# Graph attention layer with edge-type bias, output projection, residual and layer norm

A Trainium2 kernel in raw Bass, and a series of changes to it. Each change is traced through the code, then its result is given.

The sync engine streams 56 weight tiles through a four-slot ring; the scalar engine splits each into a high part, the vector and GpSimd engines compute the low part, and the tensor engine multiplies with both. During the first 24 tiles, a six-trip loop also builds the edge table: for each group of 1024 edges the vector engine writes one-hot matrices, the tensor engine runs `gather` into `bank[0]` and `scatter` into `bank[1]`, and the vector engine adds the result to `table`. The table becomes `mask`, which is added to the scores of eight head pairs before softmax, value products, projection and layer norm. Every engine runs its own instruction stream, and only counting semaphores order one engine against another. Several buffers share bytes: `node_hot`, `edge_hot` and `x_raw` lie in `v2`, `keyb` lies in `probs`, and `srcb` lies in `res`.

## The inputs

The reference program's inputs, by name, type and shape:

~~~text
x: float32 [384, 1024]
src: int32 [6144]
dst: int32 [6144]
edge_type_5: int32 [6144]
L0_gnn_edge_type_weights: float32 [4]
L0_gnn_wq: float32 [1024, 1024]
L0_gnn_bq: float32 [1024]
L0_gnn_wk: float32 [1024, 1024]
L0_gnn_bk: float32 [1024]
L0_gnn_wv: float32 [1024, 1024]
L0_gnn_bv: float32 [1024]
L0_gnn_wiq: float32 [1024, 1024]
L0_gnn_biq: float32 [1024]
L0_gnn_wik: float32 [1024, 1024]
L0_gnn_bik: float32 [1024]
L0_gnn_wiv: float32 [1024, 1024]
L0_gnn_biv: float32 [1024]
L0_gnn_wo: float32 [1024, 1024]
L0_gnn_bo: float32 [1024]
~~~

## The kernel

This version passes the check below.

~~~python
from contextlib import ExitStack
import concourse.bass as bass
import numpy as np
from concourse import mybir
F32 = mybir.dt.float32
F32R = mybir.dt.float32r
BF16 = mybir.dt.bfloat16
FP16 = mybir.dt.float16
I32 = mybir.dt.int32
ACT = mybir.ActivationFunctionType
ALU = mybir.AluOpType
AX_X = mybir.AxisListType.X
ds = bass.ds
P = 128
N = 384
NT = N // P
F = 1024
KT = F // P
HEADS = 16
D = F // HEADS
PAIRS = HEADS // 2
HALF = 512
ETYPES = 4
LN_EPS = 1e-5
E = 6144
CHUNKS = E // P
GC = 8
GROUPS = CHUNKS // GC
GE = GC * P
PACK = 8
DH = N // PACK
RING = 4
L1_TILES = 3 * KT
IV_TILE = L1_TILES
PAIR_TILE = IV_TILE + KT
WO_TILE = PAIR_TILE + 2 * PAIRS
TILES = WO_TILE + KT
LEAD = 2
POOL_COLS = 448
NEG = -3.0e38
SCALE = 1.0 / 8.0
BITS = slice(0, DH)
CODES = slice(DH, 2 * DH)
def gnn_layer(nc, x_t, x_rows, weights, bias_cols, bias_rows, edge_weights, edge_cols, edge_rows,
              key_rows, src_rows, out):
    with ExitStack() as ctx:
        def sb(name, shape, dt):
            return ctx.enter_context(nc.sbuf_tensor(name, shape, dt))
        def sem(name):
            return ctx.enter_context(nc.semaphore(name))
        x_hi, x_lo = sb("x_hi", [P, KT, N], F32R), sb("x_lo", [P, KT, N], F32R)
        att_hi, att_lo = x_hi, x_lo
        h_hi, h_lo = sb("h_hi", [P, L1_TILES, N], F32R), sb("h_lo", [P, L1_TILES, N], F32R)
        V0 = 2 * KT
        qk_hi, qk_lo = h_hi[:, V0:V0 + 4, :], h_lo[:, V0:V0 + 4, :]
        pt_hi, pt_lo = h_hi[:, V0 + 4:V0 + 7, :], h_lo[:, V0 + 4:V0 + 7, :]
        w_raw = sb("w_raw", [P, RING, F], F32)
        w_hi, w_lo = sb("w_hi", [P, RING, F], F32R), sb("w_lo", [P, RING, F], F32R)
        v2 = sb("v2", [P, NT, F], F32)
        vp_hi, vp_lo = sb("vp_hi", [P, 2, NT, 3 * D], F32R), sb("vp_lo", [P, 2, NT, 3 * D], F32R)
        probs = sb("probs", [P, 2 * NT, N], F32)
        mask = sb("mask", [P, NT, N], F32)
        ident = sb("ident", [P, P], F32)
        res = sb("res", [P, NT, F], F32)
        row = sb("row", [P, F], F32)
        bcol = sb("bcol", [P, L1_TILES + 2 * PAIRS], F32)
        neg_max, row_sum, row_inv = (sb(n, [P, 2 * NT], F32) for n in ("neg_max", "row_sum", "row_inv"))
        stats = sb("stats", [P, NT, 12], F32)
        mean_var = sb("mean_var", [P, NT, 2], F32)
        std = sb("std", [P, NT], F32)
        rstd = sb("rstd", [P, NT], F32)
        v2_flat = v2[:, :, :].rearrange("p a b -> p (a b)")
        def x_raw(s):
            return v2_flat[:, 2 * N * s:2 * N * (s + 1)].rearrange("p (k n) -> p k n", k=2)
        v2_16 = v2_flat.bitcast(BF16)
        node_hot = v2_16[:, 0:NT * GE].rearrange("p (t e) -> p t e", t=NT)
        edge_hot = v2_16[:, NT * GE:2 * NT * GE].rearrange("p (c s) -> p c s", c=GC)
        keyb = probs[:, :, :].rearrange("p a b -> p (a b)")[:, 0:2 * GE].rearrange("p (s e) -> p s e", s=2)
        res_flat = res[:, :, :].rearrange("p a b -> p (a b)")
        srcb = res_flat[:, 0:GE].bitcast(FP16).rearrange("p (s e) -> p s e", s=2)
        later = res_flat[:, GE:GE + GE // 2].bitcast(BF16)
        sel, picked = (res_flat[:, GE + GE // 2 + i * N:GE + GE // 2 + (i + 1) * N].rearrange("p (c d) -> p c d", c=GC)
                       for i in range(2))
        ec = sb("ec", [P, 3, CHUNKS], I32)
        er = sb("er", [CHUNKS, 2, P], I32)
        er_key = sb("er_key", [CHUNKS, P], F32)
        er_src = sb("er_src", [CHUNKS, P], FP16)
        srcf, dstf, key = (sb(n, [P, CHUNKS], F32) for n in ("srcf", "dstf", "key"))
        dhi, dlo3, bit, one_i, code_i, packed_i = (
            sb(n, [P, CHUNKS], I32) for n in ("dhi", "dlo3", "bit", "one_i", "code_i", "packed_i"))
        dlo = sb("dlo", [P, CHUNKS], I32)
        four = sb("four", [P, CHUNKS], F32)
        bitf, codef = sb("bitf", [P, CHUNKS], F32), sb("codef", [P, CHUNKS], F32)
        iota_i = sb("iota_i", [P, N], I32)
        iota_h = sb("iota_h", [P, N], FP16)
        unread = res_flat[:, 3 * GE - 3 * GE // 4:3 * GE].bitcast(mybir.dt.uint8).rearrange("p (s e) -> p s e", s=3)
        node_i = sb("node_i", [P, NT], I32)
        node_f = sb("node_f", [P, NT], F32)
        mov = sb("mov", [P, GC, 2 * DH], BF16)
        table = sb("table", [P, NT, 2 * DH], F32)
        table_bits = sb("table_bits", [P, NT, DH], BF16)
        n_later = sb("n_later", [P, GC], F32)
        occ, occ_i, hit = sb("occ", [P, GC], F32), sb("occ_i", [P, GC], I32), sb("hit", [P, GC], I32)
        lose, win_bit, win_code = (sb(n, [P, GC], F32) for n in ("lose", "win_bit", "win_code"))
        ew, ew_abs, ew_exp, ew_ln, ew_pos, soft = (
            sb(n, [P, ETYPES], F32) for n in ("ew", "ew_abs", "ew_exp", "ew_ln", "ew_pos", "soft"))
        tab_i = sb("tab_i", [P, NT, DH], I32)
        ident4 = sb("ident4", [P, P], F32)
        diag = picked.rearrange("p c d -> p (c d)").rearrange("p (t n) -> p t n", t=NT)
        field = probs[:, 0:NT, :].bitcast(I32).rearrange("p t (d r) -> p t d r", r=PACK)
        pick1 = probs[:, 0:NT, :]
        codes = probs[:, NT:2 * NT, :]
        bank = [ctx.enter_context(nc.psum_tensor(f"bank{i}", [P, HALF], F32)) for i in range(8)]
        acc = bank[6:8]
        gather_ps = bank[0][:, 0:GC * DH].rearrange("p (c d) -> p c d", c=GC)
        scatter_ps = bank[1][:, 0:NT * 2 * DH].rearrange("p (t d) -> p t d", t=NT)
        def v_pair(a):
            return v2[:, :, ds(a * P, P)].rearrange("p n (h d) -> p n h d", h=2)
        def v_split(vp, par):
            return vp[:, par, :, :].rearrange("p n (z d) -> p n z d", z=3)[:, :, 0:3:2, :]
        def y_bank(n, h):
            return bank[6 + h] if n == 0 else bank[2 * (n - 1) + h]
        raw_loaded = [sem(f"raw_loaded{s}") for s in range(RING)]
        x_loaded = [sem(f"x_loaded{s}") for s in range(4)]
        small_loaded = sem("small_loaded")
        edges_loaded = sem("edges_loaded")
        scratch_stored = sem("scratch_stored")
        rows_loaded = sem("rows_loaded")
        res_loaded = sem("res_loaded")
        bo_loaded = sem("bo_loaded")
        x_hi_done, x_lo_done = sem("x_hi_done"), sem("x_lo_done")
        w_hi_done, w_lo_dve, w_lo_pool = sem("w_hi_done"), sem("w_lo_dve"), sem("w_lo_pool")
        tile_done = sem("tile_done")
        acc_hi = sem("acc_hi")
        acc_free = sem("acc_free")
        consts = sem("consts")
        edge_prep = sem("edge_prep")
        at_ready, a_ready, mov_ready, table_ready = (
            sem(n) for n in ("at_ready", "a_ready", "mov_ready", "table_ready"))
        gathered, scattered = sem("gathered"), sem("scattered")
        soft_a, soft_b, soft_pos = sem("soft_a"), sem("soft_b"), sem("soft_pos")
        mask_built = sem("mask_built")
        v2_acc, v2_ready = sem("v2_acc"), sem("v2_ready")
        vp_hi_done, vp_lo_done = sem("vp_hi_done"), sem("vp_lo_done")
        scores_seen = sem("scores_seen")
        scores_ready, masked, exp_done, probs_ready = (
            sem(n) for n in ("scores_ready", "masked", "exp_done", "probs_ready"))
        pt_ready, pt_hi_done, pt_lo_done, pv_done = (
            sem(n) for n in ("pt_ready", "pt_hi_done", "pt_lo_done", "pv_done"))
        att_hi_done, att_lo_done = sem("att_hi_done"), sem("att_lo_done")
        res_ready = sem("res_ready")
        y_ready, var_ready, std_ready, out_ready = (
            sem(n) for n in ("y_ready", "var_ready", "std_ready", "out_ready"))
        stored = sem("stored")
        dve_step = sem("dve_step")
        act_step = sem("act_step")
        pool_step = sem("pool_step")
        block = ctx.enter_context(nc.Block())
        @block.sync
        def _(sp):
            for s in range(4):
                sp.dma_start(x_raw(s), x_t[:, 2 * s:2 * s + 2, :]).then_inc(x_loaded[s], 16)
                sp.dma_start(w_raw[:, s, :], weights[s, :, :]).then_inc(raw_loaded[s], 16)
            def load_tile(t, s):
                sp.wait_ge(w_hi_done, t - RING + 1)
                sp.wait_ge(w_lo_dve, t - RING + 1)
                sp.wait_ge(w_lo_pool, t - RING + 1)
                sp.dma_start(w_raw[:, s, :], weights[ds(t, 1), :, :].rearrange("a p n -> (a p) n"))\
                  .then_inc(raw_loaded[s], 16)
            def load_rows(g, slot):
                sp.dma_start(keyb[:, slot, :], key_rows[ds(g, 1), :].to_broadcast([P, GE]))\
                  .then_inc(rows_loaded, 16)
                sp.dma_start(srcb[:, slot, :], src_rows[ds(g, 1), :].to_broadcast([P, GE]))\
                  .then_inc(rows_loaded, 16)
            sp.wait_ge(edge_prep, 1)
            sp.dma_start(key_rows.rearrange("g (c e) -> (g c) e", e=P), er_key[:, :]).then_inc(scratch_stored, 16)
            sp.dma_start(src_rows.rearrange("g (c e) -> (g c) e", e=P), er_src[:, :]).then_inc(scratch_stored, 16)
            sp.wait_ge(scratch_stored, 32)
            load_rows(0, 0)
            with sp.Fori(0, GROUPS - 1) as g:
                sp.wait_ge(rows_loaded, 32 * g + 32)
                sp.wait_ge(a_ready, g)
                load_rows(g + 1, ds((g + 1) % 2, 1))
                for s in range(RING):
                    load_tile(4 * g + (RING + s), s)
            with sp.Fori(GROUPS - 1, TILES // RING - 1) as g:
                for s in range(RING):
                    load_tile(4 * g + (RING + s), s)
            for n in range(NT):
                sp.wait_ge(out_ready, n + 1)
                sp.dma_start(out[n * P:(n + 1) * P, :], res[:, n, :]).then_inc(stored, 16)
            sp.wait_ge(stored, 16 * NT)
        @block.gpsimd
        def _(pool):
            nc.gpsimd.iota(iota_i[:, :], pattern=[[1, N]], base=0, channel_multiplier=0).then_inc(consts, 1)
            nc.gpsimd.iota(node_i[:, :], pattern=[[P, NT]], base=0, channel_multiplier=1).then_inc(consts, 1)
            nc.gpsimd.memset(later[:, :], 1.0).then_inc(pool_step, 1)
            nc.gpsimd.memset(ident[:, :], 0.0).then_inc(pool_step, 1)
            pool.wait_ge(pool_step, 2)
            nc.gpsimd.affine_select(out=later[:, :], in_=later[:, :], compare_op=ALU.is_gt, fill=0.0, base=0,
                                    pattern=[[1, GE]], channel_multiplier=-1).then_inc(consts, 1)
            nc.gpsimd.affine_select(out=ident[:, :], in_=ident[:, :], compare_op=ALU.not_equal, fill=1.0, base=0,
                                    pattern=[[1, P]], channel_multiplier=-1).then_inc(consts, 1)
            def low_part(t, s):
                pool.wait_ge(w_hi_done, t + 1)
                nc.gpsimd.tensor_tensor(w_lo[:, s, 0:POOL_COLS], w_raw[:, s, 0:POOL_COLS],
                                        w_hi[:, s, 0:POOL_COLS].bitcast(F32), ALU.subtract)\
                    .then_inc(w_lo_pool, 1)
            with pool.Fori(0, 10) as g:
                for s in range(RING):
                    low_part(RING * g + s, s)
            pool.wait_ge(res_loaded, 16)
            pool.wait_ge(bo_loaded, 16)
            for n in range(NT):
                nc.gpsimd.tensor_tensor(res[:, n, :], res[:, n, :], row[:, :], ALU.add).then_inc(res_ready, 1)
            with pool.Fori(10, TILES // RING) as g:
                for s in range(RING):
                    low_part(RING * g + s, s)
        @block.scalar
        def _(act):
            act.dma_start(er[:, :, :], edge_rows).then_inc(edges_loaded, 16)
            act.dma_start(ec[:, :, :], edge_cols).then_inc(edges_loaded, 16)
            act.dma_start(ew[:, :], edge_weights.to_broadcast([P, ETYPES])).then_inc(small_loaded, 16)
            act.dma_start(bcol[:, :], bias_cols).then_inc(small_loaded, 16)
            act.dma_start(row[:, :], bias_rows[0:1, :].to_broadcast([P, F])).then_inc(small_loaded, 16)
            def high_part(t, s, raws):
                act.wait_ge(raw_loaded[s], 16 * raws)
                nc.scalar.activation(w_hi[:, s, :], w_raw[:, s, :], ACT.Copy).then_inc(w_hi_done, 1)
            def split(t, s, raws):
                act.wait_ge(tile_done, t - RING + 1)
                high_part(t, s, raws)
            for s in range(4):
                if s < LEAD:
                    high_part(s, s, 1)
                act.wait_ge(x_loaded[s], 16)
                nc.scalar.activation(x_hi[:, 2 * s:2 * s + 2, :], x_raw(s), ACT.Copy).then_inc(x_hi_done, 1)
            act.wait_ge(small_loaded, 48)
            with act.Fori(0, L1_TILES // RING) as g:
                for s in range(RING):
                    t = RING * g + s
                    high_part(t + LEAD, (s + LEAD) % RING, g + 1 + (s + LEAD) // RING)
                    act.wait_ge(tile_done, t + 1)
                    nc.scalar.activation(h_hi[:, ds(t, 1), :].rearrange("p a n -> p (a n)"), acc[s % 2][:, 0:N],
                                         ACT.Identity, bias=bcol[:, ds(t, 1)]).then_inc(acc_hi, 1)
            nc.scalar.activation(ew_abs[:, :], ew[:, :], ACT.Abs).then_inc(act_step, 1)
            act.wait_ge(act_step, 1)
            nc.scalar.activation(ew_exp[:, :], ew_abs[:, :], ACT.Exp, scale=-1.0).then_inc(act_step, 1)
            act.wait_ge(act_step, 2)
            nc.scalar.activation(ew_ln[:, :], ew_exp[:, :], ACT.Ln, bias=1.0).then_inc(soft_a, 1)
            for t in range(IV_TILE, PAIR_TILE):
                split(t + LEAD, (t + LEAD) % RING, (t + LEAD) // RING + 1)
            def evacuate(t, u, slot, which):
                act.wait_ge(tile_done, t + 1)
                nc.scalar.activation(qk_hi[:, 2 * slot + which, :], acc[which][:, 0:N], ACT.Identity,
                                     bias=bcol[:, ds(u, 1)]).then_inc(acc_hi, 1)
            def att_high(a):
                act.wait_ge(pv_done, 2 * NT * (a + 1))
                nc.scalar.activation(att_hi[:, ds(a, 1), :].rearrange("p a n -> p (a n)"), bank[5][:, 0:N],
                                     ACT.Copy).then_inc(att_hi_done, 1)
            def v_high(a, par):
                nc.scalar.activation(v_split(vp_hi, par), v_pair(a), ACT.Copy).then_inc(vp_hi_done, 1)
            def exps(a):
                for i in range(2 * NT):
                    act.wait_ge(masked, 2 * NT * a + (i + 1))
                    nc.scalar.activation(probs[:, i, :], probs[:, i, :], ACT.Exp, bias=neg_max[:, i:i + 1],
                                         scale=-1.0, accum_out=row_sum[:, i:i + 1]).then_inc(exp_done, 1)
            def pt_high(a):
                for g in range(2 * NT):
                    act.wait_ge(pt_ready, 2 * NT * a + (g + 1))
                    if g >= NT:
                        act.wait_ge(pv_done, 2 * NT * a + (g - NT + 1))
                    nc.scalar.activation(pt_hi[:, g % 3, :], bank[3 + g % 2][:, 0:N], ACT.Copy)\
                        .then_inc(pt_hi_done, 1)
            def step(j, par, first=0, more_tiles=True):
                t = PAIR_TILE + 2 * j
                a = j - 1
                s0 = (2 * par + LEAD) % RING
                raws = (t + LEAD) // RING + 1 if isinstance(j, int) else None
                if raws is None:
                    raws = first
                if not (isinstance(j, int) and j < 2):
                    att_high(a - 1)
                split(t + LEAD, s0, raws)
                if not (isinstance(j, int) and j < 1):
                    if isinstance(j, int) and a == 0:
                        act.wait_ge(v2_ready, 2 * NT)
                        act.dma_start(res[:, :, :], x_rows).then_inc(res_loaded, 16)
                        act.dma_start(row[:, :], bias_rows[1:2, :].to_broadcast([P, F])).then_inc(bo_loaded, 16)
                    v_high(a, 1 - par)
                    exps(a)
                if more_tiles:
                    evacuate(t, L1_TILES + 2 * j, par, 0)
                split(t + LEAD + 1, s0 + 1, raws)
                if not (isinstance(j, int) and j < 1):
                    pt_high(a)
                if more_tiles:
                    evacuate(t + 1, L1_TILES + 1 + 2 * j, par, 1)
            step(0, 0)
            step(1, 1)
            with act.Fori(1, PAIRS // 2) as jj:
                step(2 * jj, 0, first=jj + (PAIR_TILE + LEAD) // RING + 1)
                step(2 * jj + 1, 1, first=jj + (PAIR_TILE + 2 + LEAD) // RING + 1)
            step(PAIRS, 0, more_tiles=False)
            att_high(PAIRS - 1)
            for t in range(WO_TILE + RING, TILES):
                split(t, t % RING, t // RING + 1)
            for n in range(NT):
                act.wait_ge(var_ready, n + 1)
                nc.scalar.activation(std[:, n:n + 1], mean_var[:, n, 1:2], ACT.Sqrt, bias=LN_EPS)\
                    .then_inc(std_ready, 1)
        @block.vector
        def _(dve):
            steps = [0, 0]
            def then_settle(ins):
                steps[1] += 1
                ins.then_inc(dve_step, 1)
                dve.wait_ge(dve_step, steps[0] + steps[1])
            def new_part(before):
                steps[0], steps[1] = before, 0
            nc.vector.memset(vp_hi[:, :, :, D:2 * D].bitcast(F32), 0.0)
            nc.vector.memset(vp_lo[:, :, :, D:2 * D].bitcast(F32), 0.0).then_inc(acc_free, 2)
            nc.vector.memset(table[:, :, :], 0.0)
            nc.vector.memset(one_i[:, :], 1)
            nc.vector.memset(table_bits[:, :, :], 0.0).then_inc(table_ready, 1)
            dve.wait_ge(edges_loaded, 32)
            then_settle(nc.vector.tensor_copy(er_src[:, :], er[:, 0, :]))
            nc.vector.scalar_tensor_tensor(out=er_key[:, :], in0=er[:, 0, :], scalar=float(N), in1=er[:, 1, :],
                                           op0=ALU.mult, op1=ALU.add).then_inc(edge_prep, 1)
            def low_part(t, s):
                dve.wait_ge(w_hi_done, t + 1)
                nc.vector.tensor_tensor(w_lo[:, s, POOL_COLS:F], w_raw[:, s, POOL_COLS:F],
                                        w_hi[:, s, POOL_COLS:F].bitcast(F32), ALU.subtract)\
                    .then_inc(w_lo_dve, 1)
            for s in range(4):
                if s < LEAD:
                    low_part(s, s)
                dve.wait_ge(x_hi_done, s + 1)
                nc.vector.tensor_tensor(x_lo[:, 2 * s:2 * s + 2, :], x_raw(s),
                                        x_hi[:, 2 * s:2 * s + 2, :].bitcast(F32), ALU.subtract)\
                    .then_inc(x_lo_done, 1)
            src_i, dst_i, typ_i = ec[:, 0, :], ec[:, 1, :], ec[:, 2, :]
            nc.vector.tensor_copy(srcf[:, :], src_i)
            nc.vector.scalar_tensor_tensor(out=key[:, :], in0=src_i, scalar=float(N), in1=dst_i,
                                           op0=ALU.mult, op1=ALU.add)
            nc.vector.tensor_scalar(dhi[:, :], dst_i, 3, None, ALU.logical_shift_right)
            nc.vector.tensor_scalar(four[:, :], typ_i, 0.0, float(ETYPES), ALU.is_equal, ALU.mult)
            then_settle(nc.vector.tensor_scalar(dlo[:, :], dst_i, PACK - 1, None, ALU.bitwise_and))
            nc.vector.tensor_tensor(bit[:, :], one_i[:, :], dlo[:, :], ALU.logical_shift_left)
            nc.vector.tensor_tensor(code_i[:, :], four[:, :], typ_i, ALU.add)
            then_settle(nc.vector.tensor_scalar(dlo3[:, :], dlo[:, :], 3.0, None, ALU.mult))
            then_settle(nc.vector.tensor_tensor(packed_i[:, :], code_i[:, :], dlo3[:, :], ALU.logical_shift_left))
            nc.vector.tensor_copy(bitf[:, :], bit[:, :])
            nc.vector.tensor_copy(codef[:, :], packed_i[:, :])
            dve.wait_ge(consts, 4)
            nc.vector.tensor_copy(iota_h[:, :], iota_i[:, :])
            then_settle(nc.vector.tensor_copy(node_f[:, :], node_i[:, :]))
            def one_hots_by_node(g, slot):
                dve.wait_ge(rows_loaded, 32 * g + 32)
                dve.wait_ge(gathered, g)
                for t in range(NT):
                    ins = nc.vector.tensor_scalar(node_hot[:, t, :], srcb[:, slot, :].rearrange("p a e -> p (a e)"),
                                                  node_f[:, t:t + 1], None, ALU.is_equal)
                ins.then_inc(at_ready, 1)
                nc.vector.tensor_tensor(sel[:, :, :], iota_i[:, None, 0:DH].to_broadcast([P, GC, DH]),
                                        dhi[:, ds(GC * g, GC)].unsqueeze(2).to_broadcast([P, GC, DH]),
                                        ALU.is_equal)
            def count_later(g, slot, chunks):
                for c in chunks:
                    n = GE - P * c
                    dve.wait_ge(dve_step, steps[0] + steps[1] - 2)
                    steps[1] += 1
                    nc.vector.scalar_tensor_tensor(
                        out=unread[:, c % 3, 0:n], in0=keyb[:, slot, P * c:GE].rearrange("p a e -> p (a e)"),
                        scalar=key[:, ds(GC * g + c, 1)], in1=later[:, 0:n],
                        op0=ALU.is_equal, op1=ALU.mult, accum_out=n_later[:, c:c + 1]).then_inc(dve_step, 1)
            def one_hots_by_edge(g):
                dve.wait_ge(scattered, g)
                for c in range(GC):
                    ins = nc.vector.tensor_scalar(edge_hot[:, c, :], iota_h[:, :], srcf[:, ds(GC * g + c, 1)], None,
                                                  ALU.is_equal)
                ins.then_inc(a_ready, 1)
            def choose(g):
                mine = ds(GC * g, GC)
                dve.wait_ge(gathered, g + 1)
                then_settle(nc.vector.tensor_tensor(picked[:, :, :], gather_ps, sel[:, :, :], ALU.mult))
                then_settle(nc.vector.reduce_sum(occ[:, :], picked[:, :, :], axis=AX_X))
                then_settle(nc.vector.tensor_copy(occ_i[:, :], occ[:, :]))
                then_settle(nc.vector.tensor_tensor(hit[:, :], occ_i[:, :], bit[:, mine], ALU.bitwise_and))
                then_settle(nc.vector.tensor_tensor(lose[:, :], hit[:, :], n_later[:, :], ALU.add))
                nc.vector.scalar_tensor_tensor(out=win_bit[:, :], in0=lose[:, :], scalar=0.0, in1=bitf[:, mine],
                                               op0=ALU.is_equal, op1=ALU.mult)
                then_settle(nc.vector.scalar_tensor_tensor(out=win_code[:, :], in0=lose[:, :], scalar=0.0,
                                                           in1=codef[:, mine], op0=ALU.is_equal, op1=ALU.mult))
                nc.vector.tensor_tensor(mov[:, :, BITS], sel[:, :, :],
                                        win_bit[:, :].unsqueeze(2).to_broadcast([P, GC, DH]), ALU.mult)
                nc.vector.tensor_tensor(mov[:, :, CODES], sel[:, :, :],
                                        win_code[:, :].unsqueeze(2).to_broadcast([P, GC, DH]), ALU.mult)\
                    .then_inc(mov_ready, 1)
            def add_to_table(g):
                dve.wait_ge(scattered, g + 1)
                then_settle(nc.vector.tensor_tensor(table[:, :, :], scatter_ps, table[:, :, :], ALU.add))
                nc.vector.tensor_copy(table_bits[:, :, :], table[:, :, BITS]).then_inc(table_ready, 1)
            def evacuate(t, s):
                dve.wait_ge(acc_hi, t + 1)
                nc.vector.scalar_tensor_tensor(
                    out=h_lo[:, ds(t, 1), :].rearrange("p a n -> p (a n)"), in0=acc[s % 2][:, 0:N],
                    scalar=bcol[:, ds(t, 1)],
                    in1=h_hi[:, ds(t, 1), :].rearrange("p a n -> p (a n)").bitcast(F32),
                    op0=ALU.add, op1=ALU.subtract).then_inc(acc_free, 1)
            dve.wait_ge(small_loaded, 48)
            before = steps[1]
            STEPS_PER_GROUP = 7 + GC
            with dve.Fori(0, GROUPS) as g:
                new_part(STEPS_PER_GROUP * g + before)
                t = RING * g
                slot = ds(g % 2, 1)
                low_part(t + LEAD, 2)
                one_hots_by_node(g, slot)
                count_later(g, slot, range(0, 3))
                evacuate(t, 0)
                low_part(t + LEAD + 1, 3)
                count_later(g, slot, range(3, GC))
                one_hots_by_edge(g)
                evacuate(t + 1, 1)
                low_part(t + LEAD + 2, 0)
                choose(g)
                evacuate(t + 2, 2)
                low_part(t + LEAD + 3, 1)
                add_to_table(g)
                evacuate(t + 3, 3)
                assert steps[1] == STEPS_PER_GROUP
            new_part(STEPS_PER_GROUP * GROUPS + before)
            def lows(t):
                low_part(t + LEAD, (t + LEAD) % RING)
            lows(IV_TILE)
            then_settle(nc.vector.tensor_copy(tab_i[:, :, :], table[:, :, CODES]))
            for r in range(PACK):
                ins = nc.vector.tensor_scalar(field[:, :, :, r], tab_i[:, :, :], 3 * r, PACK - 1,
                                              ALU.logical_shift_right, ALU.bitwise_and)
            then_settle(ins)
            lows(IV_TILE + 1)
            then_settle(nc.vector.tensor_copy(codes, field[:, :, :, :].rearrange("p t d r -> p t (d r)")))
            then_settle(nc.vector.tensor_scalar(ident4[:, :], ident[:, :], float(ETYPES), None, ALU.mult))
            for t in range(NT):
                ins = nc.vector.scalar_tensor_tensor(out=diag[:, t, :], in0=codes[:, t, t * P:(t + 1) * P],
                                                     scalar=0.0, in1=ident4[:, :], op0=ALU.is_equal,
                                                     op1=ALU.mult)
            then_settle(ins)
            for t in range(NT):
                block_t = codes[:, t, t * P:(t + 1) * P]
                ins = nc.vector.tensor_tensor(block_t, block_t, diag[:, t, :], ALU.add)
            then_settle(ins)
            lows(IV_TILE + 2)
            then_settle(nc.vector.tensor_scalar(ew_pos[:, :], ew[:, :], 0.0, None, ALU.max))
            dve.wait_ge(soft_a, 1)
            then_settle(nc.vector.tensor_tensor(soft[:, :], ew_ln[:, :], ew_pos[:, :], ALU.add))
            then_settle(nc.vector.tensor_scalar(soft[:, :], soft[:, :], 1.0 / SCALE, None, ALU.mult))
            then_settle(nc.vector.tensor_scalar(mask[:, :, :], codes, 0.0, NEG, ALU.is_equal, ALU.mult))
            for c in range(ETYPES):
                then_settle(nc.vector.tensor_scalar(pick1, codes, float(c + 1), soft[:, c:c + 1],
                                                    ALU.is_equal, ALU.mult))
                then_settle(nc.vector.tensor_tensor(mask[:, :, :], mask[:, :, :], pick1, ALU.add))
                lows(IV_TILE + 3 + c)
            lows(IV_TILE + 7)
            for n in range(NT):
                for h in range(2):
                    dve.wait_ge(v2_acc, 2 * n + h + 1)
                    nc.vector.tensor_tensor(v2[:, n, h * HALF:(h + 1) * HALF], bank[2 * n + h][:, :],
                                            row[:, h * HALF:(h + 1) * HALF], ALU.add).then_inc(v2_ready, 1)
            def evacuate_pair(u, slot, which):
                dve.wait_ge(acc_hi, u + 1)
                nc.vector.scalar_tensor_tensor(
                    out=qk_lo[:, 2 * slot + which, :], in0=acc[which][:, 0:N], scalar=bcol[:, ds(u, 1)],
                    in1=qk_hi[:, 2 * slot + which, :].bitcast(F32),
                    op0=ALU.add, op1=ALU.subtract).then_inc(acc_free, 1)
            def att_low(a):
                dve.wait_ge(att_hi_done, a + 1)
                nc.vector.tensor_tensor(att_lo[:, ds(a, 1), :].rearrange("p a n -> p (a n)"), bank[5][:, 0:N],
                                        att_hi[:, ds(a, 1), :].rearrange("p a n -> p (a n)").bitcast(F32),
                                        ALU.subtract).then_inc(att_lo_done, 1)
            def v_low(a, par):
                dve.wait_ge(vp_hi_done, a + 1)
                nc.vector.tensor_tensor(v_split(vp_lo, par), v_pair(a), v_split(vp_hi, par).bitcast(F32),
                                        ALU.subtract).then_inc(vp_lo_done, 1)
            def mask_scores(a, i):
                dve.wait_ge(scores_ready, 2 * NT * a + (i + 1))
                dve.sem_inc(scores_seen, 1)
                nc.vector.tensor_tensor_reduce(out=probs[:, i, :], in0=bank[i % 3][:, 0:N], in1=mask[:, i // 2, :],
                                               scale=-SCALE, scalar=3.0e38, op0=ALU.add, op1=ALU.min,
                                               accum_out=neg_max[:, i:i + 1]).then_inc(masked, 1)
            def normalise(a, b):
                dve.wait_ge(exp_done, 2 * NT * a + (2 * b + 2))
                then_settle(nc.vector.reciprocal(row_inv[:, 2 * b:2 * b + 2], row_sum[:, 2 * b:2 * b + 2]))
                for i in (2 * b, 2 * b + 1):
                    nc.vector.tensor_scalar(probs[:, i, :], probs[:, i, :], row_inv[:, i:i + 1], None,
                                            ALU.mult).then_inc(probs_ready, 1)
            def pt_low(a):
                for g in range(2 * NT):
                    dve.wait_ge(pt_hi_done, 2 * NT * a + (g + 1))
                    nc.vector.tensor_tensor(pt_lo[:, g % 3, :], bank[3 + g % 2][:, 0:N],
                                            pt_hi[:, g % 3, :].bitcast(F32), ALU.subtract)\
                        .then_inc(pt_lo_done, 1)
            def step(j, par, more_tiles=True):
                t = PAIR_TILE + 2 * j
                a = j - 1
                s0 = (2 * par + LEAD) % RING
                start = isinstance(j, int) and j < 1
                if not (isinstance(j, int) and j < 2):
                    att_low(a - 1)
                low_part(t + LEAD, s0)
                if not start:
                    v_low(a, 1 - par)
                    if not (isinstance(a, int) and a == 0):
                        dve.wait_ge(pt_ready, 2 * NT * a)
                    mask_scores(a, 0)
                    mask_scores(a, 1)
                    mask_scores(a, 2)
                    normalise(a, 0)
                    mask_scores(a, 3)
                    mask_scores(a, 4)
                    normalise(a, 1)
                    mask_scores(a, 5)
                    normalise(a, 2)
                if more_tiles:
                    evacuate_pair(L1_TILES + 2 * j, par, 0)
                low_part(t + LEAD + 1, s0 + 1)
                if not start:
                    pt_low(a)
                if more_tiles:
                    evacuate_pair(L1_TILES + 1 + 2 * j, par, 1)
            step(0, 0)
            step(1, 1)
            before = steps[0] + steps[1]
            with dve.Fori(1, PAIRS // 2) as jj:
                new_part(2 * NT * jj + (before - 2 * NT))
                step(2 * jj, 0)
                step(2 * jj + 1, 1)
                assert steps[1] == 2 * NT
            new_part(before + 2 * NT * (PAIRS // 2 - 1))
            step(PAIRS, 0, more_tiles=False)
            att_low(PAIRS - 1)
            for t in range(WO_TILE + RING, TILES):
                low_part(t, t % RING)
            dve.wait_ge(res_ready, NT)
            for n in range(NT):
                for h in range(2):
                    half = res[:, n, h * HALF:(h + 1) * HALF]
                    dve.wait_ge(y_ready, 2 * n + h + 1)
                    then_settle(nc.vector.tensor_tensor(half, y_bank(n, h)[:, :], half, ALU.add))
                    ins = nc.vector.bn_stats(stats[:, n, 6 * h:6 * h + 6], half)
                then_settle(ins)
                nc.vector.bn_aggr(mean_var[:, n, :], stats[:, n, :]).then_inc(var_ready, 1)
                dve.wait_ge(std_ready, n + 1)
                then_settle(nc.vector.reciprocal(rstd[:, n:n + 1], std[:, n:n + 1]))
                nc.vector.tensor_scalar(res[:, n, :], res[:, n, :], mean_var[:, n, 0:1], rstd[:, n:n + 1],
                                        ALU.subtract, ALU.mult).then_inc(out_ready, 1)
        @block.tensor
        def _(pe):
            def tile_ready(t):
                pe.wait_ge(w_lo_dve, t + 1)
                pe.wait_ge(w_lo_pool, t + 1)
            def by_outputs(out_ps, s, k, moving_hi, moving_lo):
                cols = slice(k * P, (k + 1) * P)
                pe.matmul(out_ps, w_hi[:, s, cols], moving_hi, start=(k == 0), stop=False)
                pe.matmul(out_ps, w_hi[:, s, cols], moving_lo, start=False, stop=False)
                return pe.matmul(out_ps, w_lo[:, s, cols], moving_hi, start=False, stop=(k == KT - 1))
            def by_nodes(banks, s, left_hi, left_lo, start, stop, signal):
                for i, (left, right) in enumerate(((left_hi, w_hi), (left_hi, w_lo), (left_lo, w_hi))):
                    for h in range(2):
                        ins = pe.matmul(banks[h][:, :], left, right[:, s, h * HALF:(h + 1) * HALF],
                                        start=(start and i == 0), stop=(stop and i == 2))
                        if stop and i == 2:
                            ins.then_inc(signal, 1)
                return ins
            def gather(g):
                pe.wait_ge(table_ready, g + 1)
                pe.wait_ge(at_ready, g + 1)
                for c in range(GC):
                    for t in range(NT):
                        ins = pe.matmul(gather_ps[:, c, :], node_hot[:, t, c * P:(c + 1) * P], table_bits[:, t, :],
                                        start=(t == 0), stop=(t == NT - 1))
                ins.then_inc(gathered, 1)
            def scatter(g):
                pe.wait_ge(a_ready, g + 1)
                pe.wait_ge(mov_ready, g + 1)
                for t in range(NT):
                    for c in range(GC):
                        ins = pe.matmul(scatter_ps[:, t, :], edge_hot[:, c, t * P:(t + 1) * P], mov[:, c, :],
                                        start=(c == 0), stop=(c == GC - 1))
                ins.then_inc(scattered, 1)
            pe.wait_ge(x_lo_done, 4)
            with pe.Fori(0, L1_TILES // RING) as g:
                for s in range(RING):
                    t = RING * g + s
                    tile_ready(t)
                    pe.wait_ge(acc_free, t + 1)
                    for k in range(KT):
                        ins = by_outputs(acc[s % 2][:, 0:N], s, k, x_hi[:, k, :], x_lo[:, k, :])
                    ins.then_inc(tile_done, 1)
                    if s == 0:
                        gather(g)
                    if s == 2:
                        scatter(g)
            pe.wait_ge(table_ready, GROUPS + 1)
            pe.wait_ge(acc_free, L1_TILES + 2)
            for k in range(KT):
                t = IV_TILE + k
                tile_ready(t)
                for n in range(NT):
                    cols = slice(n * P, (n + 1) * P)
                    ins = by_nodes(bank[2 * n:2 * n + 2], t % RING, h_hi[:, V0 + k, cols], h_lo[:, V0 + k, cols],
                                   k == 0, k == KT - 1, v2_acc)
                if k < KT - 1:
                    ins.then_inc(tile_done, 1)
                else:
                    pe.matmul(acc[0][:, 0:1], ident[:, :], ident[:, 0:1], start=True, stop=True)\
                      .then_inc(tile_done, 1)
            def scores(a, par, b):
                q = slice(b * P, (b + 1) * P)
                for h in range(2):
                    i = 2 * b + h
                    if not (isinstance(a, int) and a == 0 and i < 3):
                        pe.wait_ge(masked, 2 * NT * a + (i - 2))
                for n, (left, right) in enumerate(((qk_hi, qk_hi), (qk_hi, qk_lo), (qk_lo, qk_hi))):
                    for h in range(2):
                        i = 2 * b + h
                        rows = slice(h * D, (h + 1) * D)
                        ins = pe.matmul(bank[i % 3][:, 0:N], left[rows, 2 * par, q], right[rows, 2 * par + 1, :],
                                        start=(n == 0), stop=(n == 2))
                        if n == 2:
                            ins.then_inc(scores_ready, 1)
            def transposes(a, g):
                h, m = divmod(g, NT)
                pe.wait_ge(probs_ready, 2 * NT * a + (2 * NT - 1 + h))
                if not (isinstance(a, int) and a == 0 and g < 2):
                    pe.wait_ge(pt_lo_done, 2 * NT * a + (g - 1))
                for b in range(NT):
                    ins = pe.transpose(bank[3 + g % 2][:, b * P:(b + 1) * P],
                                       probs[:, 2 * b + h, m * P:(m + 1) * P], ident[:, :])
                ins.then_inc(pt_ready, 1)
            def values(a, par, g):
                h, m = divmod(g, NT)
                if g == 0:
                    pe.wait_ge(vp_lo_done, a + 1)
                    if not (isinstance(a, int) and a == 0):
                        pe.wait_ge(att_lo_done, a)
                pe.wait_ge(pt_lo_done, 2 * NT * a + (g + 1))
                cols = slice(h * D, h * D + 2 * D)
                for n, (left, right) in enumerate(((vp_hi, pt_hi), (vp_hi, pt_lo), (vp_lo, pt_hi))):
                    ins = pe.matmul(bank[5][:, 0:N], left[:, par, m, cols], right[:, g % 3, :],
                                    start=(g == 0 and n == 0), stop=(g == 2 * NT - 1 and n == 2))
                ins.then_inc(pv_done, 1)
            def step(j, par):
                start = isinstance(j, int) and j < 1
                a = j - 1
                t = PAIR_TILE + 2 * j
                for which in range(2):
                    tile_ready(t + which)
                    pe.wait_ge(acc_free, L1_TILES + 2 * j + (which + 1))
                    for k in range(KT):
                        ins = by_outputs(acc[which][:, 0:N], 2 * par + which, k, h_hi[:, which * KT + k, :],
                                         h_lo[:, which * KT + k, :])
                        if k == KT - 1:
                            ins.then_inc(tile_done, 1)
                        if start:
                            continue
                        if which == 0 and k in (1, 3, 5):
                            if k == 1:
                                pe.wait_ge(acc_free, L1_TILES + 2 + 2 * j)
                                if isinstance(a, int) and a == 0:
                                    pe.wait_ge(v2_ready, 2 * NT)
                            scores(a, 1 - par, k // 2)
                        if which == 1 and k >= 1:
                            if k < KT - 1:
                                transposes(a, k - 1)
                            if k >= 3:
                                values(a, 1 - par, k - 3)
                if not start:
                    values(a, 1 - par, 2 * NT - 1)
            step(0, 0)
            step(1, 1)
            with pe.Fori(1, PAIRS // 2) as jj:
                step(2 * jj, 0)
                step(2 * jj + 1, 1)
            a = PAIRS - 1
            pe.wait_ge(acc_free, L1_TILES + 2 + 2 * PAIRS)
            for b in range(NT):
                scores(a, 1, b)
            def project(n, k, start, stop):
                cols = slice(n * P, (n + 1) * P)
                return by_nodes([y_bank(n, 0), y_bank(n, 1)], k % RING, att_hi[:, k, cols], att_lo[:, k, cols],
                                start, stop, y_ready)
            pe.wait_ge(att_lo_done, PAIRS - 1)
            for k in range(RING):
                tile_ready(WO_TILE + k)
                project(0, k, k == 0, False)
            transposes(a, 0)
            transposes(a, 1)
            for g in range(2 * NT):
                values(a, 1, g)
                if g + 2 < 2 * NT:
                    transposes(a, g + 2)
            pe.wait_ge(masked, 2 * NT * PAIRS)
            pe.wait_ge(pt_lo_done, 2 * NT * PAIRS)
            for k in range(RING):
                project(1, k, k == 0, False)
                project(2, k, k == 0, False).then_inc(tile_done, 1)
            for n in range(NT):
                for k in range(RING, KT):
                    if n == 0:
                        tile_ready(WO_TILE + k)
                    if n == 0 and k == KT - 1:
                        pe.wait_ge(att_lo_done, PAIRS)
                    project(n, k, False, k == KT - 1)
_OUT = (N, F)
def kernel(x, src, dst, edge_type_5, L0_gnn_edge_type_weights, L0_gnn_wq, L0_gnn_bq, L0_gnn_wk, L0_gnn_bk,
           L0_gnn_wv, L0_gnn_bv, L0_gnn_wiq, L0_gnn_biq, L0_gnn_wik, L0_gnn_bik, L0_gnn_wiv, L0_gnn_biv,
           L0_gnn_wo, L0_gnn_bo):
    import concourse.bacc as _bacc
    from concourse.bass_utils import run_bass_kernel_spmd as _run
    def by_out(w):
        return np.asarray(w).reshape(KT, P, KT, P).transpose(0, 3, 2, 1).reshape(KT, P, F)
    def by_in(w):
        return np.asarray(w).T.reshape(KT, P, F)
    x = np.asarray(x)
    pairs = np.stack([by_out(L0_gnn_wiq), by_out(L0_gnn_wik)], axis=1).reshape(2 * PAIRS, P, F)
    weights = np.concatenate([by_out(L0_gnn_wq), by_out(L0_gnn_wk), by_out(L0_gnn_wv), by_in(L0_gnn_wiv), pairs,
                              by_in(L0_gnn_wo)])
    flat = [np.asarray(b).reshape(KT, P) for b in (L0_gnn_bq, L0_gnn_bk, L0_gnn_bv)]
    pair_b = np.stack([np.asarray(b).reshape(KT, P) for b in (L0_gnn_biq, L0_gnn_bik)], axis=1).reshape(-1, P)
    edges = np.stack([np.asarray(e) for e in (src, dst, edge_type_5)])
    edges = edges.reshape(3, GROUPS, GC, P)[:, ::-1].reshape(3, CHUNKS, P)
    arrays = {
        "x_t": x.T.reshape(KT, P, N).transpose(1, 0, 2),
        "x_rows": x.reshape(NT, P, F).transpose(1, 0, 2),
        "weights": weights,
        "bias_cols": np.concatenate([*flat, pair_b]).T,
        "bias_rows": np.stack([np.asarray(L0_gnn_biv), np.asarray(L0_gnn_bo)]),
        "edge_weights": np.asarray(L0_gnn_edge_type_weights).reshape(1, ETYPES),
        "edge_cols": edges.transpose(2, 0, 1),
        "edge_rows": edges[:2].transpose(1, 0, 2),
    }
    arrays = {n: np.ascontiguousarray(v) for n, v in arrays.items()}
    nc = _bacc.Bacc("TRN2", target_bir_lowering=False, num_devices=1)
    args = [nc.dram_tensor(n, v.shape, mybir.dt.from_np(v.dtype), kind="ExternalInput").ap()
            for n, v in arrays.items()]
    key_rows = nc.dram_tensor("key_rows", (GROUPS, GE), F32, kind="Internal").ap()
    src_rows = nc.dram_tensor("src_rows", (GROUPS, GE), FP16, kind="Internal").ap()
    out = nc.dram_tensor("out", _OUT, F32, kind="ExternalOutput").ap()
    gnn_layer(nc, *args, key_rows, src_rows, out)
    r = _run(nc, [arrays], core_ids=[0])
    return r.results[0]["out"]
~~~

## The check

Each version is built for the chip and then run in the instruction-level simulator with its race detector on. The run must end, and the outputs must be finite and agree with the reference within bounds. A version can fail by a data race (a PSUM bank conflict among them), a semaphore race, a deadlock, NaN or inf, wrong values, a read of memory that it has not written, or a refusal by the build. The simulator fills memory that was never written with NaN and refuses most reads of bytes that still belong to an earlier tile.

## Change 1, to the kernel above

~~~diff
--- before.py
+++ after.py
@@ -581,7 +581,7 @@
                                         start=(t == 0), stop=(t == NT - 1))
                 ins.then_inc(gathered, 1)
             def scatter(g):
-                pe.wait_ge(a_ready, g + 1)
+                pe.wait_ge(a_ready, g + 2)
                 pe.wait_ge(mov_ready, g + 1)
                 for t in range(NT):
                     for c in range(GC):
~~~

The change raises the `a_ready` count that `scatter(g)` waits for on the tensor engine from `g + 1` to `g + 2`, leaving the `mov_ready` wait as it was. Two things are to be checked: whether `a_ready` can reach `g + 2` while the vector engine's `add_to_table(g)` waits on `scattered`, and whether the increments of `a_ready` over all groups cover the count that the last `scatter` needs.

The line `ins.then_inc(a_ready, 1)` in `one_hots_by_edge` is the only increment of `a_ready`, one per trip of the vector engine's loop. In group 0 it brings the count to 1, and `choose(0)` brings `mov_ready` to 1. `evacuate(t + 2, 2)` and `low_part(t + LEAD + 3, 1)` follow; they need `acc_hi` at 3 and `w_hi_done` at 6, both reached, because the tensor engine signals tile 2 before calling `scatter(0)`. `add_to_table(0)` then waits for `scattered` at 1.

That count comes only from the last matmul of `scatter(0)`, which stands at `pe.wait_ge(a_ready, g + 2)`, needing 2 and seeing 1. The second increment belongs to `one_hots_by_edge(1)`, one trip later, behind `add_to_table(0)` in the vector engine's program. Each engine waits for the other. The scalar engine stops behind them, since tile 3 follows `scatter(0)` and `tile_done` stays at 3.

Over all groups `a_ready` gets 6 increments, while `scatter(5)` asks for 7. That second fault is never reached, because group 0 already deadlocks.

Verdict: it deadlocks.

Result: the version deadlocked.

~~~text
DeadlockException: Deadlock detected!
simulate(): machine quiescent with 7 timeline(s) still parked — deadlock:
  Core 0: DVE waits for PE, PE waits for DVE.
  The program has branches, so an instruction said to be still to come may never run.
  Core 0: DVE is stuck at I-1034 (TensorTensor, kernel.py:401): scattered (Sem129) is 0 and must be >= 1. PE I-1694 (Matmult, kernel.py:588) would add 1, but comes 24 instructions after I-1670, where PE is stuck.
  Core 0: PE is stuck at I-1670 (EventSemaphore, just before kernel.py:588): a_ready (Sem125) is 1 and must be >= 2. DVE I-956 (TensorScalarPtr, kernel.py:379) adds 1 on each pass of its loop, and DVE is stuck in that loop at I-1034.
[cut]
~~~

## Change 2, to the kernel above

~~~diff
--- before.py
+++ after.py
@@ -177,15 +177,15 @@
             sp.dma_start(src_rows.rearrange("g (c e) -> (g c) e", e=P), er_src[:, :]).then_inc(scratch_stored, 16)
             sp.wait_ge(scratch_stored, 32)
             load_rows(0, 0)
-            with sp.Fori(0, GROUPS - 1) as g:
-                sp.wait_ge(rows_loaded, 32 * g + 32)
+            with sp.Fori(1, GROUPS) as g:
+                sp.wait_ge(rows_loaded, 32 * g)
                 sp.wait_ge(a_ready, g)
-                load_rows(g + 1, ds((g + 1) % 2, 1))
+                load_rows(g, ds(g % 2, 1))
                 for s in range(RING):
-                    load_tile(4 * g + (RING + s), s)
-            with sp.Fori(GROUPS - 1, TILES // RING - 1) as g:
+                    load_tile(4 * g + s, s)
+            with sp.Fori(GROUPS, TILES // RING) as g:
                 for s in range(RING):
-                    load_tile(4 * g + (RING + s), s)
+                    load_tile(4 * g + s, s)
             for n in range(NT):
                 sp.wait_ge(out_ready, n + 1)
                 sp.dma_start(out[n * P:(n + 1) * P, :], res[:, n, :]).then_inc(stored, 16)
@@ -319,8 +319,9 @@
                 steps[0], steps[1] = before, 0
             nc.vector.memset(vp_hi[:, :, :, D:2 * D].bitcast(F32), 0.0)
             nc.vector.memset(vp_lo[:, :, :, D:2 * D].bitcast(F32), 0.0).then_inc(acc_free, 2)
-            nc.vector.memset(table[:, :, :], 0.0)
-            nc.vector.memset(one_i[:, :], 1)
+            nc.vector.memset(table[:, :, :], 0.0).then_inc(gathered, 1)
+            nc.vector.memset(one_i[:, :], 1).then_inc(scattered, 1)
+            nc.vector.memset(ident4[:, :], 0.0).then_inc(a_ready, 1)
             nc.vector.memset(table_bits[:, :, :], 0.0).then_inc(table_ready, 1)
             dve.wait_ge(edges_loaded, 32)
             then_settle(nc.vector.tensor_copy(er_src[:, :], er[:, 0, :]))
@@ -356,7 +357,7 @@
             then_settle(nc.vector.tensor_copy(node_f[:, :], node_i[:, :]))
             def one_hots_by_node(g, slot):
                 dve.wait_ge(rows_loaded, 32 * g + 32)
-                dve.wait_ge(gathered, g)
+                dve.wait_ge(gathered, g + 1)
                 for t in range(NT):
                     ins = nc.vector.tensor_scalar(node_hot[:, t, :], srcb[:, slot, :].rearrange("p a e -> p (a e)"),
                                                   node_f[:, t:t + 1], None, ALU.is_equal)
@@ -374,14 +375,14 @@
                         scalar=key[:, ds(GC * g + c, 1)], in1=later[:, 0:n],
                         op0=ALU.is_equal, op1=ALU.mult, accum_out=n_later[:, c:c + 1]).then_inc(dve_step, 1)
             def one_hots_by_edge(g):
-                dve.wait_ge(scattered, g)
+                dve.wait_ge(scattered, g + 1)
                 for c in range(GC):
                     ins = nc.vector.tensor_scalar(edge_hot[:, c, :], iota_h[:, :], srcf[:, ds(GC * g + c, 1)], None,
                                                   ALU.is_equal)
                 ins.then_inc(a_ready, 1)
             def choose(g):
                 mine = ds(GC * g, GC)
-                dve.wait_ge(gathered, g + 1)
+                dve.wait_ge(gathered, g + 2)
                 then_settle(nc.vector.tensor_tensor(picked[:, :, :], gather_ps, sel[:, :, :], ALU.mult))
                 then_settle(nc.vector.reduce_sum(occ[:, :], picked[:, :, :], axis=AX_X))
                 then_settle(nc.vector.tensor_copy(occ_i[:, :], occ[:, :]))
@@ -397,7 +398,7 @@
                                         win_code[:, :].unsqueeze(2).to_broadcast([P, GC, DH]), ALU.mult)\
                     .then_inc(mov_ready, 1)
             def add_to_table(g):
-                dve.wait_ge(scattered, g + 1)
+                dve.wait_ge(scattered, g + 2)
                 then_settle(nc.vector.tensor_tensor(table[:, :, :], scatter_ps, table[:, :, :], ALU.add))
                 nc.vector.tensor_copy(table_bits[:, :, :], table[:, :, BITS]).then_inc(table_ready, 1)
             def evacuate(t, s):
@@ -581,7 +582,7 @@
                                         start=(t == 0), stop=(t == NT - 1))
                 ins.then_inc(gathered, 1)
             def scatter(g):
-                pe.wait_ge(a_ready, g + 1)
+                pe.wait_ge(a_ready, g + 2)
                 pe.wait_ge(mov_ready, g + 1)
                 for t in range(NT):
                     for c in range(GC):
~~~

The change starts `gathered`, `scattered` and `a_ready` one higher through increments on vector memsets, raises the vector and tensor engines' waits on them by one, and rebases the sync engine's two loops. Two things are to be checked: whether the sync engine's `a_ready` wait keeps `load_rows(g)` off a `keyb` and `srcb` slot still being read, and whether every shifted wait counts the starting increment exactly once.

Slot `g % 2` is written by `load_rows(g, ds(g % 2, 1))` and was last read in group `g - 2`, by `one_hots_by_node` and `count_later`. Both precede `one_hots_by_edge(g - 2)` on the vector engine, whose queue is strict FIFO according to the Trainium skill, page "PSUM — Partial Sum Buffer". `a_ready` is 1 from the `ident4` memset plus one per group, so `sp.wait_ge(a_ready, g)` needs groups 0 to `g - 2` finished with it. For `g` = 1 the memset suffices, and slot 1 has held no rows. The loops load tiles 4 to 23 and 24 to 55, each in slot `t % 4`.

The three memsets open the vector engine's program ahead of any wait. After `gather(g)`, `gathered` is `g + 2`, which `choose(g)` asks; `one_hots_by_node(g)` asks `g + 1`, covering `gather(g - 1)`. After `scatter(g)`, `scattered` is `g + 2` for `add_to_table(g)`, and `one_hots_by_edge(g)` asks `g + 1`. After `one_hots_by_edge(g)`, `a_ready` is `g + 2` for `scatter(g)`. Each semaphore ends at 7, the largest count waited for.

Verdict: it passes the check.

Result: the version passed the check.

## Change 3, on top of change 2

~~~diff
--- before.py
+++ after.py
@@ -319,9 +319,8 @@
                 steps[0], steps[1] = before, 0
             nc.vector.memset(vp_hi[:, :, :, D:2 * D].bitcast(F32), 0.0)
             nc.vector.memset(vp_lo[:, :, :, D:2 * D].bitcast(F32), 0.0).then_inc(acc_free, 2)
-            nc.vector.memset(table[:, :, :], 0.0).then_inc(gathered, 1)
-            nc.vector.memset(one_i[:, :], 1).then_inc(scattered, 1)
-            nc.vector.memset(ident4[:, :], 0.0).then_inc(a_ready, 1)
+            nc.vector.memset(table[:, :, :], 0.0)
+            nc.vector.memset(one_i[:, :], 1)
             nc.vector.memset(table_bits[:, :, :], 0.0).then_inc(table_ready, 1)
             dve.wait_ge(edges_loaded, 32)
             then_settle(nc.vector.tensor_copy(er_src[:, :], er[:, 0, :]))
@@ -357,7 +356,7 @@
             then_settle(nc.vector.tensor_copy(node_f[:, :], node_i[:, :]))
             def one_hots_by_node(g, slot):
                 dve.wait_ge(rows_loaded, 32 * g + 32)
-                dve.wait_ge(gathered, g + 1)
+                dve.wait_ge(gathered, g)
                 for t in range(NT):
                     ins = nc.vector.tensor_scalar(node_hot[:, t, :], srcb[:, slot, :].rearrange("p a e -> p (a e)"),
                                                   node_f[:, t:t + 1], None, ALU.is_equal)
@@ -375,14 +374,14 @@
                         scalar=key[:, ds(GC * g + c, 1)], in1=later[:, 0:n],
                         op0=ALU.is_equal, op1=ALU.mult, accum_out=n_later[:, c:c + 1]).then_inc(dve_step, 1)
             def one_hots_by_edge(g):
-                dve.wait_ge(scattered, g + 1)
+                dve.wait_ge(scattered, g)
                 for c in range(GC):
                     ins = nc.vector.tensor_scalar(edge_hot[:, c, :], iota_h[:, :], srcf[:, ds(GC * g + c, 1)], None,
                                                   ALU.is_equal)
                 ins.then_inc(a_ready, 1)
             def choose(g):
                 mine = ds(GC * g, GC)
-                dve.wait_ge(gathered, g + 2)
+                dve.wait_ge(gathered, g + 1)
                 then_settle(nc.vector.tensor_tensor(picked[:, :, :], gather_ps, sel[:, :, :], ALU.mult))
                 then_settle(nc.vector.reduce_sum(occ[:, :], picked[:, :, :], axis=AX_X))
                 then_settle(nc.vector.tensor_copy(occ_i[:, :], occ[:, :]))
@@ -398,7 +397,7 @@
                                         win_code[:, :].unsqueeze(2).to_broadcast([P, GC, DH]), ALU.mult)\
                     .then_inc(mov_ready, 1)
             def add_to_table(g):
-                dve.wait_ge(scattered, g + 2)
+                dve.wait_ge(scattered, g + 1)
                 then_settle(nc.vector.tensor_tensor(table[:, :, :], scatter_ps, table[:, :, :], ALU.add))
                 nc.vector.tensor_copy(table_bits[:, :, :], table[:, :, BITS]).then_inc(table_ready, 1)
             def evacuate(t, s):
@@ -582,7 +581,7 @@
                                         start=(t == 0), stop=(t == NT - 1))
                 ins.then_inc(gathered, 1)
             def scatter(g):
-                pe.wait_ge(a_ready, g + 2)
+                pe.wait_ge(a_ready, g + 1)
                 pe.wait_ge(mov_ready, g + 1)
                 for t in range(NT):
                     for c in range(GC):
~~~

The change removes the starting increments of `gathered`, `scattered` and `a_ready` and lowers the vector and tensor engines' waits on them by one, keeping the sync engine's rebased loops. Two things are to be checked: whether `a_ready` reaches the sync engine's count `g` using only rows and tiles already loaded, and whether the waits on `gathered` and `scattered` match the increments that remain.

`a_ready` now starts at 0 and gains one per `one_hots_by_edge`, so `sp.wait_ge(a_ready, g)` holds trip `g` until `one_hots_by_edge(g - 1)` is done. Ahead of it in group `g - 1` the vector engine needs rows of group `g - 1`, the low parts of tiles `4g - 2` and `4g - 1`, and the evacuation of tile `4g - 4`. The scalar engine's steps for these use high parts up to tile `4g - 1`. All of that is loaded by trip `g - 1`, or, for `g` = 1, by the first four weight loads and `load_rows(0, 0)` before the loop. The wait on `scattered` at `g - 1` was already passed in `add_to_table(g - 2)`, or asks 0 for `g` = 1. Trip `g` therefore waits only on work fed by earlier trips, and its tile loads ask `w_lo_dve` for at most `4g`, which that work has counted.

`gathered` is `g + 1` after `gather(g)`, the count `choose(g)` asks; `one_hots_by_node(g)` asks `g`. `scattered` is `g + 1` after `scatter(g)`, as `add_to_table(g)` asks; `one_hots_by_edge(g)` asks `g`. `scatter(5)` asks `a_ready` for 6, its total.

Verdict: it passes the check.

Result: the version passed the check.

## Change 4, to the kernel above

~~~diff
--- before.py
+++ after.py
@@ -407,7 +407,6 @@
                     scalar=bcol[:, ds(t, 1)],
                     in1=h_hi[:, ds(t, 1), :].rearrange("p a n -> p (a n)").bitcast(F32),
                     op0=ALU.add, op1=ALU.subtract).then_inc(acc_free, 1)
-            dve.wait_ge(small_loaded, 48)
             before = steps[1]
             STEPS_PER_GROUP = 7 + GC
             with dve.Fori(0, GROUPS) as g:
~~~

The change removes the vector engine's wait for `small_loaded` to reach 48 before its group loop, while the scalar engine keeps its own. Two things are to be checked: whether the `acc_hi` wait in `evacuate` orders the loading of `bcol` before the vector engine reads it, and whether the vector engine's later reads of `ew` and `row` are ordered after their loads.

Three DMAs on the scalar queue fill `ew`, `bcol` and `row`, each adding 16 to `small_loaded`, so 48 is their full sum; the Trainium skill, page "DMA: Bandwidth & Descriptors", says only the full count means the data landed. `act.wait_ge(small_loaded, 48)` stands ahead of the scalar engine's loop, and every activation ending in `.then_inc(acc_hi, 1)` comes after it. The vector engine's first read of `bcol` is in `evacuate(t, 0)` of group 0, behind `dve.wait_ge(acc_hi, t + 1)` with `t` = 0. `acc_hi` cannot be 1 before `small_loaded` was 48, so the load is ordered before the read. The work ahead of it in that trip, `low_part`, `one_hots_by_node` and `count_later`, touches none of the three tiles.

`ew` is first read by the vector engine for `ew_pos`, and `row` in the `v2_ready` additions. Both follow the group loop, whose last `evacuate` waited for `acc_hi` at 24, so the same 48 lies behind them. The second load of `row` is issued after `act.wait_ge(v2_ready, 2 * NT)`, once all six additions have signalled.

Verdict: it passes the check.

Result: the version passed the check.

## Change 5, on top of change 2

~~~diff
--- before.py
+++ after.py
@@ -357,7 +357,7 @@
             then_settle(nc.vector.tensor_copy(node_f[:, :], node_i[:, :]))
             def one_hots_by_node(g, slot):
                 dve.wait_ge(rows_loaded, 32 * g + 32)
-                dve.wait_ge(gathered, g + 1)
+                dve.wait_ge(gathered, g)
                 for t in range(NT):
                     ins = nc.vector.tensor_scalar(node_hot[:, t, :], srcb[:, slot, :].rearrange("p a e -> p (a e)"),
                                                   node_f[:, t:t + 1], None, ALU.is_equal)
~~~

The change lowers the `gathered` count that `one_hots_by_node(g)` waits for from `g + 1` to `g`, while `gathered` still starts with one increment from a memset. Two things are to be checked: whether the first group's writes of `node_hot` come after all reads of the `x_raw` bytes they share, and whether `gather(g - 1)` has finished reading `node_hot` before `one_hots_by_node(g)` overwrites it.

`node_hot` covers the first 3 * 1024 * 2 = 6144 bytes per partition of `v2`, and each `x_raw(s)` covers 3072, so the shared ones are `x_raw(0)` and `x_raw(1)`. Their readers are the scalar engine's copies into `x_hi` and the vector engine's subtractions into `x_lo`. Before the group loop the vector engine has passed `dve.wait_ge(x_hi_done, s + 1)` up to 4, so the copies are done. Its own subtractions stand ahead in a queue that is strict FIFO, so the `then_settle` waits on `dve_step` between them and the group loop cover them. In group 0 the wait on `gathered` is for 0, and no gather has yet read `node_hot`.

For `g` of 1 or more, the preceding trip held `choose(g - 1)`, whose line `dve.wait_ge(gathered, g + 2)` with index `g - 1` asks for `g + 1`. That is the memset's increment plus gathers 0 to `g - 1`. The increment sits on the last of 24 matmuls, and the Trainium skill, page "PSUM — Partial Sum Buffer", states this FIFO and that matmuls complete in program order. So `gather(g - 1)` has finished reading before `one_hots_by_node(g)` writes, and the lowered wait is already met.

Verdict: it passes the check.

Result: the version passed the check.

## Change 6, on top of change 2

~~~diff
--- before.py
+++ after.py
@@ -398,7 +398,7 @@
                                         win_code[:, :].unsqueeze(2).to_broadcast([P, GC, DH]), ALU.mult)\
                     .then_inc(mov_ready, 1)
             def add_to_table(g):
-                dve.wait_ge(scattered, g + 2)
+                dve.wait_ge(scattered, g + 1)
                 then_settle(nc.vector.tensor_tensor(table[:, :, :], scatter_ps, table[:, :, :], ALU.add))
                 nc.vector.tensor_copy(table_bits[:, :, :], table[:, :, BITS]).then_inc(table_ready, 1)
             def evacuate(t, s):
~~~

The change lowers the `scattered` count that `add_to_table(g)` waits for from `g + 2` to `g + 1`, while `scattered` still starts with one increment from a memset. Two things are to be checked: whether `scatter(g)` has finished writing `scatter_ps` before `add_to_table(g)` reads it, and whether `scatter(g)` has finished reading `edge_hot` and `mov` before the next group overwrites them.

`scattered` becomes 1 by the memset of `one_i`, before any scatter. `add_to_table(0)` now asks for 1, a count that `one_hots_by_edge(0)` already waited for earlier in the same trip, so the wait holds nothing. After `choose(0)` signals `mov_ready`, the vector engine needs only `acc_hi` at 3 and `w_hi_done` at 6 for `evacuate(t + 2, 2)` and `low_part(t + LEAD + 3, 1)`. Neither depends on `scatter(0)`, whose 24 matmuls start only on that `mov_ready`. They fill `scatter_ps` in thirds of 96 columns, the last third by the last eight matmuls.

No earlier line writes `bank[1]`. The `tensor_tensor` that adds `scatter_ps` to `table` can therefore read columns of `bank[1]` that have never been written. On a chip the same read would take stale PSUM data into `table`.

The operands of `scatter(g)` stay protected: `one_hots_by_edge(g + 1)` asks `scattered` for `g + 2`, the memset plus scatters 0 to `g`, before it writes `edge_hot`. `mov` is written later still, in `choose(g + 1)`. The fault is the read of `scatter_ps` in group 0.

Verdict: it reads memory that it has not written, or goes out of bounds.

Result: the version read memory that it had not written, or went out of bounds.

~~~text
RuntimeError: Attempt to read data for psum tensor bank1 (id: 2) accessed memory that's partially uninitialized
~~~
